# A change to a kernel

A Trainium2 kernel in raw Bass. Each change is traced through the code before it is run; then its result is given, and at the end why.

## The inputs

The reference program's inputs, by name, type and shape:

~~~text
L0_attn_x: float32 [32, 256, 128]
L0_attn_Wq: float32 [128, 128]
L0_attn_bq: float32 [128]
L0_attn_Wk: float32 [128, 128]
L0_attn_bk: float32 [128]
L0_attn_Wv: float32 [128, 128]
L0_attn_bv: float32 [128]
L0_attn_Wo: float32 [128, 128]
L0_attn_bo: float32 [128]
L0_attn_prior_lambda: float32 []
L0_ffn_gate_w: float32 [12, 128]
L0_ffn_expert_bias: float32 [12]
L0_ffn_w1: float32 [8, 256, 128]
L0_ffn_w2: float32 [8, 128, 256]
~~~

## The kernel

This version passes the check below. Parts that the changes do not touch are left out, as marked.

~~~python
from contextlib import ExitStack
import concourse.bass as bass
from concourse import mybir
F32 = mybir.dt.float32
F32R = mybir.dt.float32r
BF16 = mybir.dt.bfloat16
I32 = mybir.dt.int32
ALU = mybir.AluOpType
ACT = mybir.ActivationFunctionType
AX = mybir.AxisListType
P = 128
def wait(eng, sem, value):
    if not (isinstance(value, int) and value <= 0):
        eng.wait_ge(sem, value)
# ... lines 15 to 21 left out
def build(nc, x, wq, bq, wk, bk, wv, bv, wo, bo, lam, gate, ebias, w1, w2, ident, tri, prior, out, reach):
    N, D = x.shape
    E = gate.shape[1]
    FE = w1.shape[1] // 256
    L = prior.shape[0]
# ... lines 27 to 35 left out
    DENSE = (1, 7)
# ... lines 37 to 40 left out
    TS = max(n for _, n in SEG)
    GS = 256
    groups = [FE * n * P // GS if q in DENSE else (2 * n * P + FE * (GS - 1)) // GS for q, (_, n) in enumerate(SEG)]
# ... lines 44 to 64 left out
    ROUTED = [q for q in range(NSEG) if q not in DENSE]
# ... lines 66 to 68 left out
    chunks = [(n + 3) // 4 for n in tiles]
# ... lines 70 to 74 left out
    _, DE = counted(DENSE, [n // 2 for n in tiles])
    LB, _ = counted(DENSE, chunks)
    K0 = through(chunks)
    KB, KE = counted(ROUTED, chunks)
    H0 = through((n + 7) // 8 for n in tiles)
    OFF = [tiles[0] if q == 1 else 0 for q in range(NSEG)]
    def chunk(q, k):
        return 4 * k, min(4 * k + 4, tiles[q])
# ... lines 83 to 88 left out
    def added(b, step, q, t0, t1, each=1):
        for i, t in enumerate(range(t0, t1)):
# ... lines 91 to 96 left out
    for j in range(9):
        added(17 + j, 0, 3, 2 * j, 2 * j + 2)
    added(25, 2, 3, 18, 20)
    added(26, 0, 3, 20, 24)
    added(30, 0, 4, 12, 14)
    added(31, 0, 4, 14, 22)
    added(32, 0, 4, 22, 24)
    def plan(nxt):
        if not nxt:
            return {}
        nk = chunks[nxt]
# ... lines 108 to 118 stand in the diff
            for i, g in enumerate(groups_at):
                plans.setdefault(g, []).append((what, i))
        return plans
    BESIDE = 9
    def landed(q):
        return sum(32 * tiles[i] for i in ROUTED[NTH[q] % 2:NTH[q] + 1:2])
    assert D == P and FE * 256 == w1.shape[1] and KT == 2 and G * J == H and E == 12 and FE == 8
    ROOM = {q: (CAP[q], NTH[q] % 2) for q in ROUTED}
    xg_all = {(n, i): nc.dram_tensor(f"xg{n}_{i}", (n * GS, 2 * D), BF16).ap() for n, i in sorted(set(ROOM.values()))}
    yg_all = {(n, i): nc.dram_tensor(f"yg{n}_{i}", (n * GS + 16, D), F32).ap() for n, i in sorted(set(ROOM.values()))}
    kq_kept = nc.dram_tensor("kq_kept", (P, 4, L), BF16).ap()
    PARTS = {room: {ROOM[3]: 2, ROOM[4]: 5}.get(room, 1) for room in ROOM.values()}
    xg = {q: xg_all[ROOM[q]] for q in ROUTED}
    yg = {q: yg_all[ROOM[q]] for q in ROUTED}
    with ExitStack() as ctx:
        def sb(name, shape, dt=F32):
            return ctx.enter_context(nc.sbuf_tensor(name, shape, dt))
        def sem(name):
            return ctx.enter_context(nc.semaphore(name))
        x_all = sb("x_all", [P, TILES * D])
        big = sb("big", [P, 2 * YB * D])
        w1_f = big[:, 0:FE * 256].rearrange("p (e f) -> p e f", f=256)
        y_back = big[:].rearrange("p (t c d) -> p t c d", c=2, d=D)
# ... lines 142 to 147 stand in the diff
        tri_f = sb("tri_f", [P, P])
        tri_h = sb("tri_h", [P, P], BF16)
        ones_h = sb("ones_h", [P, P], BF16)
        zeros = sb("zeros", [P, 2 * D], BF16)
        rank = sb("rank", [P, E])
        first_slot = sb("first_slot", [P, NG])
        neg_half = sb("neg_half", [P, TS])
        stats = sb("stats", [P, TS, 6])
        meanvar = sb("meanvar", [P, TS, 2])
        var_eps = sb("var_eps", [P, TS])
# ... lines 158 to 160 left out
        xt_f = sb("xt_f", [P, 2, 4 * P])
        logits = sb("logits", [P, TS, E])
        masked = sb("masked", [P, TS, E])
        eq = sb("eq", [P, TS, E])
        ranked = sb("ranked", [P, TS, E])
# ... lines 166 to 169 left out
        hot0 = sb("hot0", [P, TS, E])
        hot1 = sb("hot1", [P, TS, E])
        chosen = sb("chosen", [P, TS * E], BF16)
# ... lines 173 to 175 left out
        ND = max(tiles[q] for q in DENSE)
        mix = sb("mix", [P, ND, E])
# ... lines 178 to 191 left out
        base = sb("base", [P, E])
        slot_e = logits
# ... lines 194 to 238 left out
        bias_parts = sb("bias_parts", [P, 3, D], BF16)
        three_rows = sb("three_rows", [P, P], BF16)
        banks = ctx.enter_context(nc.psum_tensor("banks", [P, 8, 512], F32))
        x_in = [sem(f"x_in{s}") for s in range(HALF)]
        consts_in, w1_in, w2_in, gate_in, attn_in = (
            sem("consts_in"), sem("w1_in"), sem("w2_in"), sem("gate_in"), sem("attn_in"))
        zero_in = {k: sem(f"zero_in{k[0]}_{k[1]}") for k in xg_all}
        out_stored = sem("out_stored")
        pool_set, dve_set, pool_split, ffn_ready, tri_ready, attn_ready, attn_pool_ready = (
            sem("pool_set"), sem("dve_set"), sem("pool_split"), sem("ffn_ready"), sem("tri_ready"), sem("attn_ready"),
# ... lines 249 to 258 stand in the diff
            "up_done h_ready down_done y_ready").split()}
        scattered = [sem(f"scattered{i}") for i in range(2)]
        cols_in = [sem(f"cols_in{i}") for i in range(RX // 2)]
        y_out = [sem(f"y_out{i}") for i in range(RY // 2)]
        gathered = [sem(f"gathered{t}") for t in range(YB)]
        kq_in = [sem(f"kq_in{i}") for i in range(2)]
        kq_out = sem("kq_out")
        combined, dense_added = sem("combined"), sem("dense_added")
        A = {n: sem(f"a_{n}") for n in (
            "stats_done var_ready rstd_ready rstd_step norm_step xn_ready xn_turned xt_hi_ready xt_ready "
            "kq_done kq_hi_ready kq_ready v_done v_ready "
# ... lines 270 to 275 left out
        def tile_cols(t, n=1):
            return x_all[:, bass.ds(t * D, n * D)]
        block = ctx.enter_context(nc.Block())
        @block.sync
        def _(sp):
# ... lines 281 to 285 left out
            def clear(n, i, part=0):
                rows = xg_all[n, i].rearrange("(n p) c -> p n c", p=P)
                k = 2 * n // PARTS[n, i]
                sp.dma_start(rows[:, part * k:part * k + k, :], bc(zeros[:], 1, k)).then_inc(zero_in[n, i], 16)
# ... lines 290 to 293 left out
            sp.dma_start(ident_f[:], ident).then_inc(consts_in, 16)
            sp.dma_start(tri_f[:], tri).then_inc(consts_in, 16)
            sp.dma_start(gate_t[:], gate).then_inc(gate_in, 16)
            sp.dma_start(ebias_b[:], ebias.broadcast_to([P, E])).then_inc(gate_in, 16)
# ... lines 298 to 324 left out
            def store_y(q, g):
# ... lines 326 to 331 left out
                rows = yg[q][g * GS:(g + both) * GS, :]
                sp.dma_start(rows.rearrange("(a p j) d -> p a (j d)", a=both, p=P),
                             y_rows[:, m % RY:m % RY + both].rearrange("p a j d -> p a (j d)")
                             ).then_inc(y_out[m // 2 % (RY // 2)], 16)
            def store_out(q):
                t0, nt = SEG[q]
                if q in DENSE:
# ... lines 339 to 356 left out
            def keep_rows(b):
# ... lines 358 to 360 left out
                for part, rows in enumerate((kq_hi, kq_lo)):
                    sp.dma_start(kq_kept[:, 2 * part:2 * part + 2, :], rows[:]).then_inc(kq_out, 16)
# ... lines 363 to 399 left out
        U, Y, GR, GD, TF = (0, 1), (2, 3), 4, 5, 7
        ST, MX, PV, M = (0, 1), (2, 3, 4), 5, (6, 7)
        def MB(b):
            return PV if b < 2 else M[0]
        RB, RK = 6, 0
        @block.tensor
        def _(pe):
            def turn_tokens(q, k):
                m = K0[q] + k
                wait(pe, R["xn_ready"], m + 1)
                wait(pe, R["xtf_ready"], m)
                t0, t1 = chunk(q, k)
# ... lines 412 to 418 stand in the diff
                    wait(pe, R["ranks_read"], NTH[q])
                if q == 7:
# ... lines 421 to 429 stand in the diff
                if q == 0:
                    pe.wait_ge(tri_ready, 1)
                pe.matmul(banks[:, RB, RK:RK + nt * E], tri_h[:], chosen[:, 0:nt * E], start=True, stop=False,
                          skip_group_check=True)
                for k in range(1, nt + 1):
                    mm = pe.matmul(banks[:, RB, RK + k * E:RK + (nt + 1) * E], ones_h[:],
                                   chosen[:, 0:(nt + 1 - k) * E], start=False, stop=k == nt, skip_group_check=True)
                mm.then_inc(R["ranked_done"], 1)
            def route(q):
# ... lines 439 to 448 stand in the diff
                count_ranks(q)
                if q == 0:
                    pe.wait_ge(ffn_ready, 1)
                    dense_up(1, 0)
                    dense_up(1, 1)
            def load_owners(q, g):
                n = min(8, groups[q] - g)
                return nc.values_load_multi_w_load_instructions(
                    owner[0:1, q % 4, g:g + n], engines=[pe.engine], min_val=0, max_val=(FE - 1) * WE,
                    skip_runtime_bounds_check_because="owner is min(FE - 1) times WE")[1]
            def up(q, g, e):
# ... lines 460 to 463 left out
                hi, lo = (x_cols[:, m // 2 % (RX // 2), part, bass.ts(m % 2, GS)] for part in range(2))
                first_layer(n, hi, lo, e)
            def first_layer(n, hi, lo, e):
                for c in range(2):
                    o = banks[:, U[n % 2], bass.ts(c, GS)]
                    w_hi = w_all[:, bass.ds(e + c * P, P)]
                    w_lo = w_all[:, bass.ds(e + 256 + c * P, P)]
                    pe.matmul(o, w_hi, hi, start=True, stop=False)
                    pe.matmul(o, w_hi, lo, start=False, stop=False)
                    mm = pe.matmul(o, w_lo, hi, start=False, stop=True)
                mm.then_inc(C["up_done"], 1)
            def dense_up(q, g):
# ... lines 476 to 479 left out
                first_layer(n, xd_hi[:, bass.ts(g // FE, GS)], xd_lo[:, bass.ts(g // FE, GS)], g % FE * WE)
            def dense_down(q, g):
                down(q, g, g % FE * WE)
            def dense_experts(q, begun=0, nxt=None):
                for g in range(groups[q] + 2):
                    if begun <= g < groups[q]:
                        dense_up(q, g)
                    if q == 1 and g == 2:
                        pe.wait_ge(w2_in, 16)
                    if g >= 2:
                        dense_down(q, g - 2)
# ... lines 491 to 497 stand in the diff
                m = g + (EB[q] if q not in DENSE else EE[6] if q == 7 else 0)
                if g % 2 == 0:
                    wait(pe, C["y_ready"], n - 2 if g else n - 1)
                for c in range(2):
                    w = w_all[:, bass.ds(e + 512 + 2 * c * P, 2 * P)].bitcast(F32)
                    for j in range(2):
                        o = banks[:, Y[m // 2 % 2], bass.ts(2 * (m % 2) + j, P)]
                        mm = pe.matmul(o, h_f[:, n % 4, bass.ds(c * GS + j * P, P)], w, start=c == 0 and j == 0,
                                       stop=c == 1, skip_group_check=True)
                mm.then_inc(C["down_done"], 1)
# ... lines 508 to 510 left out
            def experts(q, nxt=None, b=None, held=None):
                ng = groups[q]
                at = plan(nxt)
                begun = 0 if held is None else 2
                held = held or first_owners(q)
                for g in range(ng + 2):
                    if begun <= g < ng:
                        up(q, g, held[g])
                    if g == 1 and b is not None:
                        banks_left(b)
                    if g % 8 == 7 and g + 1 < ng:
                        held.update(zip(range(g + 1, g + 9), load_owners(q, g + 1)))
                    if 2 <= g < ng + 2:
                        down(q, g - 2, held.pop(g - 2))
                    for what, i in at.get(g, ()):
# ... lines 526 to 531 stand in the diff
                    if q == 0 and g == 1:
                        turn_tokens_of(0)
                    if q == 0 and g == 6:
                        count_ranks(2)
                    if q == 0 and g == 11:
                        pe.wait_ge(attn_pool_ready, 1)
                        pe.wait_ge(bias_ready, 1)
                        project(0)
                    if q == 0 and g == 12:
                        pe.wait_ge(R["xtf_ready"], K0[3])
                        values(0)
# ... lines 543 to 547 left out
                pe.wait_ge(A["max_done"], 16 * b + 10 if b < NBATCH else 16 * b)
                wait(pe, A["ot_ready"], b - 1)
                wait(pe, A["shift_ready"], 2 * b + 1 if b < NBATCH else 2 * b)
                wait(pe, A["x_added"], b - 1)
            def banks_back(q, nxt=None):
                pe.wait_ge(C["h_ready"], GE[q])
                pe.wait_ge(C["y_ready"], GE[q])
                if nxt:
                    pe.wait_ge(R["xtf_ready"], K0[nxt + 1])
                    pe.wait_ge(R["ranks_read"], NTH[nxt] + 1)
            pe.wait_ge(zeros_ready, 1)
# ... lines 559 to 565 stand in the diff
                wait(pe, A["x_added"], b - 3)
                for t in range(KT):
                    mm = pe.transpose(banks[:, MB(b), bass.ts(t, P)], a_xn[:, t, :], ident_f[:])
                mm.then_inc(A["xn_turned"], 1)
            def project(b):
                wait(pe, A["xt_ready"], b + 1)
                for which, w_hi, w_lo in ((0, wq_hi, wq_lo), (1, wk_hi, wk_lo)):
                    o = banks[:, MB(b), bass.ts(which, L)]
                    pe.matmul(o, w_hi[:], a_xt_hi[:], start=True, stop=False)
                    pe.matmul(o, w_hi[:], a_xt_lo[:], start=False, stop=False)
                    pe.matmul(o.rearrange("p (t c) -> p t c", t=KT), bias_parts[:, which, :], bc(three_rows[:], 1, KT),
                              start=False, stop=False)
                    mm = pe.matmul(o, w_lo[:], a_xt_hi[:], start=False, stop=True)
                mm.then_inc(A["kq_done"], 1)
            def values(b):
                wait(pe, A["xt_ready"], b + 1)
                wait(pe, A["shift_ready"], 2 * b - 1)
                for t in range(KT):
                    o = banks[:, M[1], bass.ts(t, P)]
                    pe.matmul(o, a_xt_hi[:, bass.ts(t, P)], wv_hi[:], start=True, stop=False)
                    pe.matmul(o, a_xt_hi[:, bass.ts(t, P)], wv_lo[:], start=False, stop=False)
                    mm = pe.matmul(o, a_xt_lo[:, bass.ts(t, P)], wv_hi[:], start=False, stop=True)
                mm.then_inc(A["v_done"], 1)
            def raw_half(rb, par, v, k):
                gp, qt, j = raw_tile(v)
                r, g = 32 * j, 2 * gp + k
                return pe.matmul(banks[:, MX[(16 * rb + v) % 3], bass.ts(k, L)],
                                 q_in[r:r + 32, par, g, bass.ts(qt, P)], k_op[r:r + 32, par, g, :],
                                 start=k == 0, stop=True, skip_group_check=True)
            def score_half(b, par, u, k):
                gp, kt, j = u // 8, u % 8 // 4, u % 4
                r, g = 32 * j, 2 * gp + k
                return pe.matmul(banks[:, ST[u % 2], bass.ts(k, L)], k_op[r:r + 32, par, g, bass.ts(kt, P)],
# ... lines 599 to 614 left out
            def add_band(bank, tile, r):
# ... lines 616 to 618 left out
                return pe.matmul(banks[32 * r:32 * r + 32, bank, :].rearrange("p (k c) -> p k c", k=2)[:, :, c0:c1],
                                 thirds[:], bc(band_parts[:, first:first + c1 - c0], 1, 2),
                                 start=False, stop=True, skip_group_check=True)
            def prior_to_scores(b, u0):
                for u in (u0, u0 + 1):
                    for r in range(4):
                        mm = add_band(ST[u % 2], u % 8 // 4, r)
                    mm.then_inc(A["st_done"], 1)
            def prior_to_raws(rb, v0):
                for v in (v0, v0 + 1):
                    for r in range(4):
                        mm = add_band(MX[(16 * rb + v) % 3], raw_tile(v)[1], r)
                    mm.then_inc(A["raw_done"], 1)
            def weighted(b, par, w):
# ... lines 633 to 639 left out
                for j in range(J):
                    v = v_op[:, par, kt, J * k + j].rearrange("p s c -> p (s c)")[:, bass.ds(16 * gp, 32)]
                    mm = pe.matmul(banks[32 * j:32 * j + 32, PV, bass.ts(k, L)], v,
                                   probs[:, w // 2 % 2, j, bass.ts(k, L)],
                                   start=w == 0, stop=gp == 1 and kt == 1, skip_group_check=True)
                mm.then_inc(A["pv_done"], 1)
            def turn_cols(b, par, gp):
                wait(pe, A["cols_ready"], 2 * b + gp + 1)
                o = banks[:, M[1], :].bitcast(BF16)
                for k in range(2):
                    for qt in range(KT):
                        mm = pe.transpose(o[:, bass.ts(2 * k + qt, P)],
                                          max_cols[:, gp, k, qt].rearrange("p j c -> p (j c)"), ident_h[:])
                mm.then_inc(A["cols_turned"], 1)
            def turn(b, par, ahead=True, main=True, behind=True, then=None, held=None):
                nxt = 1 - par
                for s in range(8):
# ... lines 657 to 686 left out
                    if s == 4:
                        if main:
                            weighted(b, par, 2)
                        if behind:
# ... lines 691 to 693 left out
                            for qt in range(KT):
                                for k in range(2):
                                    mm = pe.transpose(banks[:, M[1], bass.ts(2 * qt + k, P)],
                                                      ot_sb[:, k, bass.ts(qt, P)], ident_f[:])
                            mm.then_inc(A["ot_turned"], 1)
                    if s == 5:
                        if main:
                            weighted(b, par, 3)
                        if behind:
                            wait(pe, A["o_ready"], b)
                            for t in range(KT):
                                mm = pe.transpose(banks[:, M[1], bass.ts(t, P)], o_n[:, t, :], ident_f[:])
                            mm.then_inc(A["on_turned"], 1)
                    if s == 6:
                        if main:
                            weighted(b, par, 4)
                        if behind:
# ... lines 711 to 713 left out
                            for t in range(KT):
                                o = banks[:, M[0], bass.ts(t, P)]
                                pe.matmul(o, three_rows[:], bias_parts[:, 2, :], start=True, stop=False)
                                mm = pe.matmul(o, o_t[:, bass.ts(t, P)], wstage[:, 3, :], start=False, stop=True)
                            mm.then_inc(A["proj_done"], 1)
# ... lines 719 to 734 left out
            turn(-1, 1, main=False, behind=False)
            turn(0, 0, behind=False)
            held = None
            for b in range(1, NBATCH):
                if b in PHASES:
                    q, nxt = PHASES[b]
                    experts(q, nxt, b, held)
                    banks_back(q, nxt)
                then = PHASES.get(b + 1, (None,))[0]
                held = first_owners(then) if then else None
                turn(b, b % 2, ahead=b < NBATCH - 1, then=then, held=held)
            turn(NBATCH, 0, ahead=False, main=False)
            experts(6, 7)
            dense_experts(7)
        @block.scalar
        def _(act):
# ... lines 751 to 757 stand in the diff
                t0, t1 = chunk(q, k)
                turned = banks[:, TF, 0:(t1 - t0) * P]
                if q not in DENSE:
                    act.activation(xt_f[:, m % 2, 0:(t1 - t0) * P], turned, ACT.Copy).then_inc(R["xtf_ready"], 1)
                    return
                if q == 7:
# ... lines 764 to 769 stand in the diff
                nt = SEG[q][1]
                act.activation(tanh_gap[:, 0:nt], gap[:, 0:nt], ACT.Tanh, scale=0.5).then_inc(R["tanh_ready"], 1)
# ... lines 772 to 779 stand in the diff
                xt = tile_cols(SEG[q][0] + t)
                act.activation(xt, xt, ACT.Identity, bias=z_bias[:, q % 2, t:t + 1],
                               scale=z_scale[:, q % 2, t:t + 1]).then_inc(R["zero_added"], 1)
            def by_parity(ap, slots=False):
                return ap.rearrange("p (c s j) -> p c j s" if slots else "p (c j s) -> p c j s", c=2, j=2)
            def silu(q, g):
                n = GB[q] + g
                wait(act, C["up_done"], n + 1)
                wait(act, C["down_done"], n - 3)
                u, f = banks[:, U[n % 2], :], h_f[:, n % 4, :]
                if q not in DENSE:
                    u, f = by_parity(u, True), by_parity(f)
                act.activation(f, u, ACT.Silu).then_inc(C["h_ready"], 1)
            def dense_experts(q, zero=(), nxt=None):
                for g in range(groups[q] + 2):
                    if g < groups[q]:
                        silu(q, g)
                    if g == 0 and q == 1:
                        weigh(1)
                    if g == 2 and q == 1:
                        for t in range(tiles[1]):
                            add_zero_expert(1, t)
                    if g >= 3:
                        for i in zero[2 * g - 6:2 * g - 4]:
# ... lines 804 to 809 stand in the diff
                if g % 2 == 0 and g + 1 < groups[q]:
                    return
                both = g % 2 + 1
                wait(act, C["down_done"], n + 1)
                wait(act, y_out[m // 2 % (RY // 2)], 16 * (m // RY))
                first = m - g % 2
                act.activation(y_rows[:, first % RY:first % RY + both].rearrange("p a j d -> p (a j d)"),
                               banks[:, Y[m // 2 % 2], 0:both * GS], ACT.Copy).then_inc(C["y_ready"], both)
            def experts(q, nxt=None, zero=()):
                ng = groups[q]
                at = plan(nxt)
                for g in range(ng + 2):
                    if g < ng:
                        silu(q, g)
                    if 13 <= g:
                        for i in zero[g - 13:g - 12]:
                            add_zero_expert(*i)
                    if 2 <= g < ng + 2:
                        take_y(q, g - 2)
# ... lines 829 to 834 stand in the diff
                        token_cols_of(0)
                    if q == 0 and g == 5:
                        weigh(2)
                    if q == 0 and g == 11:
                        act.wait_ge(attn_ready, 1)
                        high_part(0)
                    if q == 0 and g == 14:
                        token_cols_of(1)
                    if q == 0 and g == 16:
                        high_part(1)
            wv4 = w_all[:].rearrange("p (e c) -> p e c", c=WE)
            def high_weights():
                act.wait_ge(w1_in, 16)
                act.activation(wv4[:, :, 0:256], w1_f, ACT.Copy).then_inc(high_ready, 1)
            high_weights()
            route(0)
            def token_cols_of(b):
                wait(act, A["xn_turned"], b + 1)
                wait(act, A["v_done"], b)
                act.activation(a_xt_hi[:], banks[:, MB(b), 0:L], ACT.Copy).then_inc(A["xt_hi_ready"], 1)
            def high_part(b):
                wait(act, A["kq_done"], b + 1)
                wait(act, kq_out, 32 * b)
                act.activation(kq_hi[:].rearrange("p w c -> p (w c)"), banks[:, MB(b), :],
                               ACT.Copy).then_inc(A["kq_hi_ready"], 1)
            def turn(b, par, ahead=True, main=True, behind=True, zero=None):
                for s in range(8):
                    if s == 2 and behind:
                        wait(act, A["pv_done"], 8 * b)
                        wait(act, A["ot_turned"], b - 1)
                        act.activation(ot_sb[:].rearrange("p k c -> p (k c)"),
                                       banks[:, PV, :], ACT.Copy).then_inc(A["ot_ready"], 1)
                    for u in (2 * s, 2 * s + 1):
                        if main:
# ... lines 869 to 871 left out
                            act.activation(probs[:, four % 2, u % 4, :], banks[:, ST[u % 2], :],
                                           ACT.Exp).then_inc(A["exp_done"], 1)
                    if zero:
                        q, t0, t1 = zero
                        for t in range(t0 + s * (t1 - t0) // 8, t0 + (s + 1) * (t1 - t0) // 8):
# ... lines 877 to 881 left out
                    if s == 5 and behind:
                        wait(act, A["on_turned"], b)
                        wait(act, A["proj_done"], b - 1)
                        act.activation(o_t[:], banks[:, M[1], 0:L], ACT.Copy).then_inc(A["o_ready2"], 1)
            dense_experts(1, [(0, t) for t in range(tiles[0])], 2)
            experts(0)
            turn(-1, 1, main=False, behind=False, zero=ZERO[-1])
            turn(0, 0, behind=False)
            for b in range(1, NBATCH):
                if b in PHASES:
                    experts(*PHASES[b])
                turn(b, b % 2, ahead=b < NBATCH - 1, zero=ZERO.get(b))
            turn(NBATCH, 0, ahead=False, main=False)
            experts(6, 7, [(7, t) for t in range(tiles[7])])
            dense_experts(7)
# ... lines 897 to 902 stand in the diff
            pool.memset(base[:], FAR)
            pool.memset(ones_h[:], 1.0)
            pool.iota(first_slot[:], pattern=[[GS, NG]], base=0, channel_multiplier=0,
                      allow_small_or_imprecise_dtypes=True)
            pool.iota(rank[:], pattern=[[-1, E]], base=E, channel_multiplier=0,
                      allow_small_or_imprecise_dtypes=True).then_inc(pool_set, 1)
            pool.memset(neg_half[:], -0.5)
            pool.memset(q_in[:], 0.0).then_inc(pool_set, 1)
            pool.memset(max_cols[:], 0.0)
# ... lines 912 to 917 stand in the diff
                pool.tensor_scalar(var_eps[:, half], meanvar[:, half, 1], EPS, 1.0, ALU.add,
                                   ALU.mult).then_inc(R["eps_added"], 1)
                pool.wait_ge(R["eps_added"], H0[q] + h + 1)
                pool.tensor_tensor(rstd[:, half], var_eps[:, half], neg_half[:, half],
                                   ALU.pow).then_inc(R["rstd_done"], 1)
            def token_root_all(q):
                nh = (SEG[q][1] + 7) // 8
                pool.wait_ge(R["aggr_done"], H0[q] + nh)
                whole = slice(OFF[q], OFF[q] + SEG[q][1])
                pool.tensor_scalar(var_eps[:, whole], meanvar[:, whole, 1], EPS, 1.0, ALU.add,
                                   ALU.mult).then_inc(R["eps_added"], nh)
                pool.wait_ge(R["eps_added"], H0[q] + nh)
                pool.tensor_tensor(rstd[:, whole], var_eps[:, whole], neg_half[:, whole],
                                   ALU.pow).then_inc(R["rstd_done"], nh)
# ... lines 932 to 937 left out
            def scatter_rows(q, t0, t1, paced=None):
                if t0 == 0:
                    pool.wait_ge(R["split_done"], KE[q])
# ... lines 941 to 944 left out
                for t in range(t0, t1):
                    for c in range(2):
                        pace(paced, c)
                        pool.indirect_dma_start(
                            xg[q], bass.IndirectOffsetOnAxis(slots[:, q % 4, c, t:t + 1], 0),
                            xs[:, NTH[q] % 2, t, :], None, bounds_check=CAP[q] * GS - 1,
                            oob_is_err=False).then_inc(scattered[NTH[q] % 2], 16)
            def gather_rows(q, t0, t1, paced=None):
# ... lines 953 to 955 left out
                wait(pool, combined, TB[q] + t1 - YB)
                for t in range(t0, t1):
                    for c in range(2):
                        pace(paced, c)
                        i = (TB[q] + t) % YB
                        pool.indirect_dma_start(
                            y_back[:, i, c, :], None, yg[q],
                            bass.IndirectOffsetOnAxis(slots[:, q % 4, c, t:t + 1], 0)).then_inc(gathered[i], 16)
# ... lines 964 to 977 left out
            def root(S, b, n, ve, rs, mv):
# ... lines 979 to 982 left out
                wait(pool, S["xn_ready"], b)
                pool.tensor_tensor(rs[:], ve[:], neg_half[:, 0:n], ALU.pow).then_inc(S["rstd_ready"], 1)
            def norm_apply(S, b, tile0, n, mv, rs, dst):
                wait(pool, S["var_ready"], b + 1)
                wait(pool, S["xn_turned"], b)
# ... lines 988 to 991 left out
                pool.tensor_tensor(dst[:], dst[:], bc(rs[:], 2, D), ALU.mult).then_inc(S["xn_ready"], 1)
# ... lines 993 to 997 left out
            def spread(rows, q, t0, t1, b, steps, first=0):
                n = 2 * (t1 - t0)
                normed = b + (first > 5)
                for t in range(t0, t1):
                    at = [first + (2 * (t - t0) + c) * steps // n for c in range(2)]
                    if normed * 8 + 6 <= b * 8 + at[0] and normed + 3 < NBATCH:
                        batch_norm(normed + 3)
                        normed += 1
                    same = at[0] == at[1]
                    counts = [16 * b + 2 * at[0] + (1 if same else 2), 16 * b + 2 * at[1] + 2]
                    rows(q, t, t + 1, (A["st_done"], *counts))
                if normed * 8 + 6 <= b * 8 + first + steps and normed + 3 < NBATCH:
                    batch_norm(normed + 3)
            def beside_block(rows, q, t0, t1, block, done="y_ready", root=None, over=None):
                n = 2 * (t1 - t0)
                g0, ng = over or (1, groups[block])
                halves = list(range((SEG[root][1] + 7) // 8)) if root else []
                for i, t in enumerate(range(t0, t1)):
# ... lines 1016 to 1018 left out
                    rows(q, t, t + 1, (C[done], GB[block] + after[0], GB[block] + after[1]))
# ... lines 1020 to 1033 left out
            for b, t0, t1 in ((0, 9, 12), (1, 12, 16), (2, 16, 20)):
                spread(gather_rows, 0, 4 + 2 * b, 6 + 2 * b, b, 4)
                spread(scatter_rows, 2, t0, t1, b, 4, 4)
# ... lines 1037 to 1041 left out
            for b in range(4, 15):
                t1 = t0 + (3 if b in (6, 10) else 2)
                spread(gather_rows, 2, 2 * b - 8, 2 * b - 6, b, 4)
                spread(scatter_rows, 3, t0, t1, b, 4, 4)
                t0 = t1
# ... lines 1047 to 1050 left out
            for b in range(16, 24):
                t1 = t0 + 4 - b % 2
                spread(gather_rows, 3, 2 * b - 32, 2 * b - 30, b, 4)
                spread(scatter_rows, 4, t0, t1, b, 4, 4)
                t0 = t1
# ... lines 1056 to 1075 left out
        def _(dve):
            def norm_stats(S, b, tile0, n, st, mv):
                q = next(i for i in range(HALF) if SEG[i][0] <= tile0 < SEG[i][0] + tiles[i])
                if q in DENSE:
# ... lines 1080 to 1082 left out
                wait(dve, S["stats_done"], b)
                for t in range(n):
                    i = dve.bn_stats(st[:, t, :], tile_cols(tile0 + t))
                i.then_inc(S["stats_done"], 1)
            def norm_moments(S, b, n, st, mv):
                wait(dve, S["stats_done"], b + 1)
                wait(dve, S["xn_ready"], b)
# ... lines 1090 to 1098 left out
            def token_stats(q, k):
# ... lines 1100 to 1104 left out
                for t in range(*chunk(q, k)):
                    i = dve.bn_stats(stats[:, OFF[q] + t, :], tile_cols(t0 + t))
                i.then_inc(R["stats_done"], 1)
            def token_moments(q, h):
                dve.wait_ge(R["stats_done"], min(K0[q] + 2 * h + 2, K0[q + 1]))
                wait(dve, R["xn_ready"], 0 if q == 1 else K0[q])
                for t in range(OFF[q] + 8 * h, OFF[q] + min(8 * h + 8, SEG[q][1])):
                    i = dve.bn_aggr(meanvar[:, t, :], stats[:, t, :])
                i.then_inc(R["aggr_done"], 1)
            def token_rows(q, k):
                dve.wait_ge(R["rstd_done"], H0[q] + k // 2 + 1)
                wait(dve, R["xn_turned"], 0 if q == 1 else K0[q] + max(0, k + 1 - XB // 4))
                for t in range(*chunk(q, k)):
# ... lines 1118 to 1120 left out
                i.then_inc(R["xn_ready"], 1)
            def token_split(q, k):
                if NTH[q] >= 2:
                    dve.wait_ge(scattered[NTH[q] % 2], landed(ROUTED[NTH[q] - 2]))
                dve.wait_ge(R["xn_ready"], K0[q] + k + 1)
                t0, t1 = chunk(q, k)
                four, r0 = slice(t0, t1), (OFF[q] + t0) % XB
                dve.tensor_copy(xs[:, NTH[q] % 2, four, 0:D], xn[:, r0:r0 + t1 - t0, :]).then_inc(R["hi_done"], 1)
                dve.wait_ge(R["hi_done"], KB[q] + k + 1)
                dve.tensor_tensor(xs[:, NTH[q] % 2, four, D:2 * D], xn[:, r0:r0 + t1 - t0, :], xs[:, NTH[q] % 2, four, 0:D],
                                  ALU.subtract).then_inc(R["split_done"], 1)
# ... lines 1132 to 1134 left out
            def best_expert(q):
                nt = SEG[q][1]
                dve.wait_ge(R["gate_done"], K0[q + 1])
                link(dve.tensor_tensor(logits[:, 0:nt], banks[:, GD if q in DENSE else GR, 0:nt * E].rearrange("p (t e) -> p t e", e=E),
                                       bc(ebias_b[:], 1, nt), ALU.add))
                link(dve.tensor_reduce(top0[:, 0:nt], logits[:, 0:nt], AX.X, ALU.max))
                link(dve.tensor_tensor(eq[:, 0:nt], logits[:, 0:nt], bc(top0[:, 0:nt], 2, E), ALU.is_equal))
            def best_once(q):
# ... lines 1143 to 1145 left out
                link(dve.tensor_tensor(hot0[:, 0:nt], bc(rank[:], 1, nt), bc(first0[:, 0:nt], 2, E), ALU.is_equal))
# ... lines 1147 to 1149 left out
            def next_expert(q):
                nt = SEG[q][1]
                link(dve.scalar_tensor_tensor(masked[:, 0:nt], hot0[:, 0:nt], LOWEST, logits[:, 0:nt], ALU.mult, ALU.add))
# ... lines 1153 to 1155 left out
            def next_once(q):
                nt = SEG[q][1]
                link(dve.tensor_tensor(eq[:, 0:nt], masked[:, 0:nt], bc(top1[:, 0:nt], 2, E), ALU.is_equal))
                link(dve.tensor_tensor(ranked[:, 0:nt], eq[:, 0:nt], bc(rank[:], 1, nt), ALU.mult))
                link(dve.tensor_reduce(first1[:, 0:nt], ranked[:, 0:nt], AX.X, ALU.max))
                link(dve.tensor_tensor(hot1[:, 0:nt], bc(rank[:], 1, nt), bc(first1[:, 0:nt], 2, E), ALU.is_equal))
                if q in DENSE:
                    return
                wait(dve, R["ranked_done"], NTH[q])
                dve.tensor_tensor(chosen[:, 0:nt * E].rearrange("p (t e) -> p t e", e=E), hot0[:, 0:nt], hot1[:, 0:nt],
# ... lines 1166 to 1169 left out
            def weights(q):
# ... lines 1171 to 1176 left out
                dve.scalar_tensor_tensor(z0[:, 0:nt], first0[:, 0:nt], float(E - FE), wts[:, q % 4, 0, 0:nt], ALU.is_le, ALU.mult)
                link(dve.scalar_tensor_tensor(z1[:, 0:nt], first1[:, 0:nt], float(E - FE), wts[:, q % 4, 1, 0:nt],
# ... lines 1179 to 1185 left out
            def expert_bases(q):
                nt = SEG[q][1]
                dve.wait_ge(R["ranked_done"], NTH[q] + 1)
                counts = banks[:, RB, RK + nt * E:RK + nt * E + FE]
# ... lines 1190 to 1198 left out
            def slot_owners(q):
# ... lines 1200 to 1203 left out
                dve.tensor_tensor(slot_e[:, 0:nt], banks[:, RB, RK:RK + nt * E].rearrange("p (t e) -> p t e", e=E),
# ... lines 1205 to 1218 left out
            def all_moments(q):
                for k in range(chunks[q]):
                    token_stats(q, k)
                    if k % 2 == 1 or k == chunks[q] - 1:
                        token_moments(q, k // 2)
            def all_rows(q):
                for k in range(chunks[q]):
# ... lines 1226 to 1230 left out
            def all_splits(q):
                for k in range(chunks[q]):
# ... lines 1233 to 1238 left out
            def dense_low(q, k):
                t0, t1 = chunk(q, k)
                m = K0[q] + k
                dve.wait_ge(R["xtf_ready"], m + 1)
                dve.tensor_tensor(xd_lo[:, t0 * P:t1 * P], xt_f[:, m % 2, 0:(t1 - t0) * P], xd_hi[:, t0 * P:t1 * P],
                                  ALU.subtract).then_inc(R["low_ready"], 1)
            def mixture(q):
                nt = tiles[q]
                dve.tensor_tensor(pick0[:, 0:nt], hot0[:, 0:nt], bc(wts[:, q % 4, 0, 0:nt], 2, E), ALU.mult)
                link(dve.tensor_tensor(pick1[:, 0:nt], hot1[:, 0:nt], bc(wts[:, q % 4, 1, 0:nt], 2, E), ALU.mult))
                dve.tensor_tensor(mix[:, 0:nt], pick0[:, 0:nt], pick1[:, 0:nt], ALU.add).then_inc(R["mix_ready"], 1)
                dve.wait_ge(R["mix_ready"], DENSE.index(q) + 1)
            def dense_sums(q, g):
# ... lines 1252 to 1256 left out
                for i in range(2):
                    for j in range(2):
                        t = g // FE * 2 + j
                        xt = tile_cols(SEG[q][0] + t)
                        y = dve.scalar_tensor_tensor(xt, banks[:, Y[m // 2 % 2], bass.ts(2 * i + j, P)],
# ... lines 1262 to 1268 left out
            def dense_experts(q, nxt=None):
                after = {p: ((5, 12 + p),) for p in range(8)}
                after.update((p, ((6, p - 8),)) for p in range(8, 12))
                for g in range(groups[q] + 3):
                    if nxt and BESIDE - 1 <= g < BESIDE + chunks[nxt] - 1:
                        k = g - BESIDE + 1
                        if k >= 4:
                            token_split(nxt, k - 4)
                            dve.wait_ge(R["split_done"], KB[nxt] + k - 3)
# ... lines 1278 to 1295 left out
            def experts(q, nxt=None):
                ng = groups[q]
                at = plan(nxt)
                between = (2, 3, 4, 5, 8, 11, 12, 13, 14, 15, 16, 17)
                fine = nxt in (3, 4, 5, 6)
                for g in range(max(ng, *at, 0) + 1):
                    for what, i in at.get(g, ()):
                        if what == "stats":
                            token_stats(nxt, i)
                        if what == "moments":
                            token_moments(nxt, i)
                        if what == "norm":
                            token_norm(nxt, i)
                        if what == "rows":
                            token_rows(nxt, i)
                        if what == "split":
                            token_split(nxt, i)
                        if what == "first" and not fine:
                            first_choice(nxt)
                        if what == "first" and fine:
                            (best_expert, best_once)[i](nxt)
                        if what == "second" and not fine:
                            second_choice(nxt)
                        if what == "second" and fine:
                            (next_expert, next_once)[i](nxt)
                        if what == "weights":
                            weights(nxt)
                        if what == "bases":
                            expert_bases(nxt)
                        if what == "slots" and not fine:
                            token_slots(nxt)
                        if what == "slots" and fine:
                            (slot_owners, slot_picks)[i](nxt)
                        if what == "low":
                            dense_low(nxt, i)
                        if what == "mix":
# ... lines 1332 to 1344 left out
            def key_constants():
                iv = ident_f[:].rearrange("p (j c) -> p j c", c=32)
# ... lines 1347 to 1349 left out
            def bias_constants():
                done(dve.tensor_reduce(thirds_f[:], ident_f[0:96, :].rearrange("p (j c) -> p c j", c=32), AX.X, ALU.add))
# ... lines 1352 to 1374 left out
            def maxima(b, v):
# ... lines 1376 to 1379 left out
                dve.tensor_reduce(row_max[:, gp, :, qt, j], banks[:, MX[(16 * b + v) % 3], :].rearrange("p (k c) -> p k c", k=2),
# ... lines 1381 to 1390 left out
            def merge(b, par, gp):
# ... lines 1392 to 1395 left out
                dve.tensor_tensor(q_op[:, two, :].rearrange("p g c -> p (g c)"),
                                  banks[:, M[1], :].bitcast(BF16)[:, 0:2 * L],
                                  q_in[:, par, two, :].rearrange("p g c -> p (g c)"), ALU.add).then_inc(A["shift_ready"], 1)
            def take_values(b):
                wait(dve, A["v_done"], b + 1)
                dve.tensor_tensor(v_op[:, b % 2, :, :, 0:3:2, 0:HD],
                                  banks[:, M[1], 0:KT * D].rearrange("p (t h s d) -> p t h s d", t=KT, s=2, d=HD),
                                  bc(bv_b[:].rearrange("p (h s d) -> p h s d", s=2, d=HD), 1, KT),
                                  ALU.add).then_inc(A["v_ready"], 1)
            def token_low(b):
                wait(dve, A["xt_hi_ready"], b + 1)
                dve.tensor_tensor(a_xt_lo[:], banks[:, MB(b), 0:L], a_xt_hi[:], ALU.subtract).then_inc(A["xt_ready"], 1)
            def low_part_of(b):
                wait(dve, A["kq_hi_ready"], b + 1)
                dve.tensor_tensor(kq_lo[:].rearrange("p w c -> p (w c)"), banks[:, MB(b), :],
                                  kq_hi[:].rearrange("p w c -> p (w c)"), ALU.subtract).then_inc(A["kq_ready"], 1)
            def turn(b, par, ahead=True, main=True, behind=True):
                nxt = 1 - par
                for s in range(8):
# ... lines 1415 to 1434 left out
                    if s == 4 and behind:
                        wait(dve, A["ot_turned"], b)
                        wait(dve, A["on_turned"], b - 1)
                        ov = banks[:, M[1], :].rearrange("p (q h c) -> p q h c", q=KT, c=16)
# ... lines 1439 to 1451 left out
                    if s == 7 and behind:
# ... lines 1453 to 1455 left out
                        dve.tensor_tensor(xt, banks[:, M[0], 0:KT * D], xt,
# ... lines 1457 to 1465 left out
            dve.wait_ge(gate_in, 32)
            dve.wait_ge(pool_set, 2)
            dve.tensor_copy(ident_h[:], ident_f[:])
# ... lines 1469 to 1498 left out
            turn(-1, 1, main=False, behind=False)
            turn(0, 0, behind=False)
            for b in range(1, NBATCH):
                if b in PHASES:
                    experts(*PHASES[b])
                turn(b, b % 2, ahead=b < NBATCH - 1)
            turn(NBATCH, 0, ahead=False, main=False)
# ... lines 1506 to 1509 left out
def kernel(**inputs):
# ... lines 1511 to 1516 left out
    B, L, D = x.shape
# ... lines 1518 to 1528 left out
    arrays = {
# ... lines 1530 to 1535 left out
        "gate": f32("L0_ffn_gate_w").T,
# ... lines 1537 to 1552 left out
~~~

## The check

Each version is built for the chip and then run in the instruction-level simulator with its race detector on. The run must end, and the outputs must be finite and agree with the reference within bounds. A version can fail by a data race, a semaphore race, a deadlock, NaN or inf, wrong values, a read of memory that it has not written, or a refusal by the build. The simulator fills memory that was never written with NaN and refuses most reads of bytes that still belong to an earlier tile.

## Change 1, to the kernel above

~~~diff
--- before.py
+++ after.py
@@ -108,11 +108,12 @@
         at = {"stats": range(nk), "moments": [min(2 * h + 1, nk - 1) for h in range((nk + 1) // 2)],
               "rows": [3 + 2 * k for k in range(nk)], "split": [4 + 2 * k for k in range(nk)],
               "turn": [6 + 2 * k for k in range(nk)], "gate": [7 + 2 * k for k in range(nk)],
+              "logits": [8 + 2 * k for k in range(nk)],
               "first": (2 * nk + 6, 2 * nk + 7), "second": (2 * nk + 8, 2 * nk + 9),
               "ranks": (2 * nk + 11,), "weigh": (2 * nk + 11,), "weights": (2 * nk + 11,), "bases": (2 * nk + 12,),
               "slots": (2 * nk + 13, 2 * nk + 14)}
         if nxt in DENSE:
-            at = {"stats": (0, 0), "moments": (0,), "rows": (3, 4), "turn": (5, 6), "gate": (6, 7), "low": (7, 8),
+            at = {"stats": (0, 0), "moments": (0,), "rows": (3, 4), "turn": (5, 6), "gate": (6, 7), "logits": (7, 8), "low": (7, 8),
                   "first": (8,), "second": (9,), "weigh": (10,), "weights": (11,), "mix": (12,)}
         plans = {}
         for what, groups_at in at.items():
@@ -142,6 +143,8 @@
         probs = sb("probs", [P, 2, J, 2 * L])
         w_all = sb("w_all", [P, FE * WE], BF16)
         gate_t = sb("gate_t", [P, E])
+        gate_p = sb("gate_p", [P, 32])
+        lines = sb("lines", [P, 2, P])
         ebias_b = sb("ebias_b", [P, E])
         ident_f = sb("ident_f", [P, P])
         ident_h = sb("ident_h", [P, P], BF16)
@@ -249,10 +252,11 @@
             sem("attn_pool_ready"))
         high_ready = sem("high_ready")
         zeros_ready = sem("zeros_ready")
+        gate_ready = sem("gate_ready")
         bias_ready = sem("bias_ready")
         waits_met = sem("waits_met")
         R = {n: sem(f"r_{n}") for n in (
-            "stats_done aggr_done eps_added rstd_done xn_ready xn_turned xtf_ready gate_done hi_done split_done "
+            "stats_done aggr_done eps_added rstd_done xn_ready xn_turned xtf_ready lines_done lines_ready gate_done hi_done split_done "
             "step gap_ready tanh_ready weights_ready chosen_ready ranked_done ranks_read "
             "owners_ready slots_ready zero_ready zero_added low_ready mix_ready").split()}
         C = {n: sem(f"c_{n}") for n in (
@@ -412,7 +416,7 @@
                 for t in range(t1 - t0):
                     mm = pe.transpose(banks[:, TF, bass.ts(t, P)], xn[:, (OFF[q] + t0 + t) % XB, :], ident_f[:])
                 mm.then_inc(R["xn_turned"], 1)
-            def gate_logits(q, k):
+            def gate_lines(q, k):
                 m = K0[q] + k
                 wait(pe, R["xtf_ready"], m + 1)
                 if k == 0 and q not in DENSE:
@@ -421,9 +425,17 @@
                     pe.wait_ge(A["ot_ready"], NBATCH)
                 t0, t1 = chunk(q, k)
                 for t in range(t1 - t0):
-                    mm = pe.matmul(banks[:, GD if q in DENSE else GR, bass.ts(t0 + t, E)], xt_f[:, m % 2, bass.ts(t, P)], gate_t[:],
-                                   start=True, stop=True)
-                mm.then_inc(R["gate_done"], 1)
+                    mm = pe.matmul(banks[32 * t:32 * t + 32, GD if q in DENSE else GR, 3 * P:4 * P], gate_p[:],
+                                   xt_f[:, m % 2, bass.ts(t, P)], start=True, stop=True)
+                mm.then_inc(R["lines_done"], 1)
+            def gate_logits(q, k):
+                m = K0[q] + k
+                wait(pe, R["lines_ready"], m + 1)
+                t0, t1 = chunk(q, k)
+                n = t1 - t0
+                picked = ident_f[0:32 * n, 0:32 * n].rearrange("p (t e) -> p t e", e=32)[:, :, 0:E]
+                pe.matmul(banks[:, GD if q in DENSE else GR, t0 * E:t1 * E].rearrange("p (t e) -> p t e", e=E),
+                          lines[0:32 * n, m % 2, :], picked, start=True, stop=True).then_inc(R["gate_done"], 1)
             def count_ranks(q):
                 nt = SEG[q][1]
                 wait(pe, R["chosen_ready"], NTH[q] + 1)
@@ -439,10 +451,16 @@
                 nk = chunks[q]
                 for k in range(nk):
                     turn_tokens(q, k)
+                    if k >= 2:
+                        gate_logits(q, k - 2)
                     if k >= 1:
-                        gate_logits(q, k - 1)
+                        gate_lines(q, k - 1)
                 if q == 0:
                     turn_tokens(1, 0)
+                gate_logits(q, nk - 2)
+                gate_lines(q, nk - 1)
+                if q == 0:
+                    gate_lines(1, 0)
                 gate_logits(q, nk - 1)
                 if q == 0:
                     gate_logits(1, 0)
@@ -491,7 +509,9 @@
                     if nxt and BESIDE <= g < BESIDE + chunks[nxt]:
                         turn_tokens(nxt, g - BESIDE)
                     if nxt and BESIDE < g <= BESIDE + chunks[nxt]:
-                        gate_logits(nxt, g - BESIDE - 1)
+                        gate_lines(nxt, g - BESIDE - 1)
+                    if nxt and BESIDE + 1 < g <= BESIDE + chunks[nxt] + 1:
+                        gate_logits(nxt, g - BESIDE - 2)
             def down(q, g, e):
                 n = GB[q] + g
                 wait(pe, C["h_ready"], n + 1)
@@ -526,6 +546,8 @@
                         if what == "turn":
                             turn_tokens(nxt, i)
                         if what == "gate":
+                            gate_lines(nxt, i)
+                        if what == "logits":
                             gate_logits(nxt, i)
                         if what == "ranks":
                             count_ranks(nxt)
@@ -559,7 +581,7 @@
             for _ in range(80):
                 pe.matmul(banks[:, U[0], 0:2 * D], zeros[:, 0:P], zeros[:], start=True, stop=True)
             pe.wait_ge(consts_in, 32)
-            pe.wait_ge(gate_in, 32)
+            pe.wait_ge(gate_ready, 1)
             def turn_tokens_of(b):
                 wait(pe, A["xn_ready"], b + 1)
                 wait(pe, A["kq_ready"], b)
@@ -751,7 +773,7 @@
             def token_cols(q, k):
                 m = K0[q] + k
                 wait(act, R["xn_turned"], m + 1)
-                wait(act, R["gate_done"], m - 1)
+                wait(act, R["lines_done"], m - 1)
                 read = [d for d in DENSE if K0[d] <= m - 2 < K0[d + 1]]
                 if read:
                     act.wait_ge(R["low_ready"], LB[read[0]] + m - 1 - K0[read[0]])
@@ -764,6 +786,13 @@
                     act.wait_ge(C["up_done"], GE[1])
                 act.activation(xt_f[:, m % 2, 0:(t1 - t0) * P], turned, ACT.Copy)
                 act.activation(xd_hi[:, t0 * P:t1 * P], turned, ACT.Copy).then_inc(R["xtf_ready"], 1)
+            def token_lines(q, k):
+                m = K0[q] + k
+                wait(act, R["lines_done"], m + 1)
+                wait(act, R["gate_done"], m - 1)
+                n = 32 * (chunk(q, k)[1] - chunk(q, k)[0])
+                act.activation(lines[0:n, m % 2, :], banks[0:n, GD if q in DENSE else GR, 3 * P:4 * P],
+                               ACT.Copy).then_inc(R["lines_ready"], 1)
             def weigh(q):
                 wait(act, R["gap_ready"], q + 1)
                 wait(act, R["weights_ready"], q)
@@ -772,8 +801,13 @@
             def route(q):
                 for k in range(chunks[q]):
                     token_cols(q, k)
+                    if k >= 1:
+                        token_lines(q, k - 1)
                 if q == 0:
                     token_cols(1, 0)
+                token_lines(q, chunks[q] - 1)
+                if q == 0:
+                    token_lines(1, 0)
                 weigh(q)
             def add_zero_expert(q, t):
                 wait(act, R["zero_ready"], q + 1)
@@ -804,6 +838,8 @@
                             add_zero_expert(*i)
                     if nxt and BESIDE <= g < BESIDE + chunks[nxt]:
                         token_cols(nxt, g - BESIDE)
+                    if nxt and BESIDE < g <= BESIDE + chunks[nxt]:
+                        token_lines(nxt, g - BESIDE - 1)
             def take_y(q, g):
                 n = GB[q] + g
                 m = EB[q] + g
@@ -829,6 +865,8 @@
                     for what, i in at.get(g, ()):
                         if what == "turn":
                             token_cols(nxt, i)
+                        if what == "gate":
+                            token_lines(nxt, i)
                         if what == "weigh":
                             weigh(nxt)
                     if q == 0 and g == 1:
@@ -897,6 +935,7 @@
         @block.gpsimd
         def _(pool):
             pool.memset(zeros[:], 0.0).then_inc(zeros_ready, 1)
+            pool.memset(gate_p[:], 0.0)
             pool.memset(scan0[:], 0.0)
             pool.memset(scan1[:], 0.0)
             pool.memset(scan2[:], 0.0)
@@ -912,6 +951,8 @@
             pool.memset(v_op[:], 0.0).then_inc(pool_set, 1)
             pool.wait_ge(pool_set, 3)
             pool.memset(v_op[:, :, :, :, 0:3:2, HD:HD + 1], 1.0)
+            pool.wait_ge(gate_in, 32)
+            pool.tensor_copy(gate_p[:, 0:E], gate_t[:]).then_inc(gate_ready, 1)
             def token_root(q, h):
                 pool.wait_ge(R["aggr_done"], H0[q] + h + 1)
                 half = slice(OFF[q] + 8 * h, OFF[q] + min(8 * h + 8, SEG[q][1]))
~~~

### Trace

1. The diff, in order.
 - `plan`: adds "logits" one group after "gate", at 8+2k for routed segments and at (7, 8) for a dense one.
 - SBUF: adds `gate_p` [P, 32] and `lines` [P, 2, P] in F32, 1152 bytes a partition.
 - Semaphores: adds `gate_ready`, `lines_done`, `lines_ready`.
 - PE: `gate_lines` writes columns 384:512 of bank GR=4 or GD=5, one 32-partition quadrant per tile. `gate_logits` reads `lines` and writes columns t0*E:t1*E of the same bank.
 - PE callers: `route`, `dense_experts`, `experts`; the start-up wait becomes `gate_ready`.
 - ACT: `token_cols` now waits on `lines_done`; `token_lines` copies the bank to `lines`; its callers are `route`, `dense_experts`, `experts`.
 - Pool: memset of `gate_p`, a wait on `gate_in`, a copy of the gate columns.

2. Operands. For `gate_lines`, lhsT is `gate_p` [128, 32] and rhs is one tile of `xt_f` [128, 128], giving [32, 128] at partition 32t, a legal column tile position. For `gate_logits`, lhsT is `lines[0:32n]` with M=128, and the moving side is [32n, n, 12] picked from the identity, giving [128, n*12]. Row 32t+e selects tile t, expert e, so the values are the wanted logits. Columns 12 to 31 of `gate_p` are zero, so the unpicked rows of `lines` are finite zeros.

3. Do the lines overlap the logits in the bank? Segment 4 has 28 tiles, whose logits end at column 336, below 384. `start=True` for the lines clears the written bits of the bank in those quadrants; the Trainium skill's PSUM page says only bits are cleared, not data, and nothing accumulates across these groups. Earlier logits stay intact.

4. Who fills `gate_p`? Pool does `pool.memset(gate_p[:], 0.0)` and later `pool.tensor_copy(gate_p[:, 0:E], gate_t[:]).then_inc(gate_ready, 1)`, after `gate_in` reaches 32. Each Q7 core serves its own 16 partitions in both instructions, and `pool.wait_ge(pool_set, 3)` between them, whose increments come from Pool instructions after the memset, orders the copy behind it. PE waits for `gate_ready` before any routing. This closes.

5. The single bank region for lines: is it safe in `route`? The PE order at trip k is turn(k), gate_logits(k-2), gate_lines(k-1). At k=2 it runs gate_logits(0), which waits `lines_ready` ≥ 1, and only then gate_lines(1). So ACT has finished copying chunk 0 before the region is rewritten. At the tail, gate_logits(nk-2) comes before gate_lines(nk-1), and gate_lines(1, 0) uses bank 5 while ACT reads bank 4. ACT's token_lines(k) waits `lines_done` for chunk k, which on PE follows logits(k-2) or later writes. `route` holds.

6. The two slots of `lines` and `xt_f`. `token_lines` at m waits `gate_done` ≥ m-1, so the logits of m-2 have read slot m%2. `token_cols` waits `lines_done` ≥ m-1, so the lines matmul of m-2 has read its `xt_f` slot. Both close.

7. `experts` with a routed next segment. Lines of chunk k fall at group 7+2k, logits at 8+2k, lines of k+1 at 9+2k. The logits, with their wait on `lines_ready`, always stand between two lines writes. This closes.

8. `dense_experts(1, ..., 2)` on PE. Inside one trip the printed order is turn_tokens(g-9), then `gate_lines(nxt, g - BESIDE - 1)`, then `gate_logits(nxt, g - BESIDE - 2)`. Segment 2 has tiles up to index 19 scattered, hence at least 5 chunks. At g=10 PE runs turn(1) and lines(0). At g=11 it runs turn(2), lines(1), and only after that logits(0). The order is the reverse of `route`.
 Question: does anything make lines(1) wait for ACT's token_lines(0)?

9. ACT at g=10 runs silu(10), then `token_cols(nxt, 1)`, then `token_lines(nxt, 0)`. PE's lines(1) has `wait(pe, R["xtf_ready"], m + 1)` with m=K0[2]+1; that increment comes from token_cols(2, 1), issued before token_lines(2, 0). The k==0 wait on `ranks_read` does not apply to chunk 1.

10. Other waits on PE before lines(1) at g=11.
 - dense_down(1, 9) waits `h_ready` for silu(9), issued on ACT at g=9, ahead of the copy. Its `y_ready` wait applies to even groups only, and down(1, 8) at g=10 stands before lines(0) in the PE queue, so it cannot depend on a copy that waits for lines(0).
 - turn_tokens(2, 2) waits `xn_ready`, made by DVE, and `xtf_ready` ≥ K0[2]+2, which is token_cols(2, 1) again. The printed DVE norm path waits on `rstd_done` and `xn_turned`, not on `lines_ready`.
 - dense_up(1, 11) has its waits left out; the two-slot U bank needs silu(9), issued before the copy.
 The first PE wait on `lines_ready` for chunk 0 is the one in logits(0), after the overwrite.

11. The consequence. ACT's read of bank 4, columns 384:512, partitions 0 to 127 for chunk 0 and PE's write of the same bytes for chunk 1 have no order. The same bank and quadrants are touched by two engines, which the Trainium skill calls a PSUM collision. If the write came first, chunk 0 would also get chunk 1's logits.

12. `experts(6, 7)`. The dict order puts "gate" before "logits". At g=7 PE runs gate_lines(7, 1), then gate_logits(7, 0). ACT at g=6 runs token_cols(7, 1), then token_lines(7, 0). The same hole appears in bank 5.

13. Deadlock check: lines(0) at g=10 needs token_cols(0) only; token_lines(0) needs lines(0); logits(0) needs token_lines(0). No cycle arises.

14. Weighing. The operands, slots and initial writes close; growth is small. The unordered write over a region still to be read, in the first dense phase and again before segment 7, rests on printed lines. The forecast is a data race over the PSUM bank, reported before any value comparison.

Verdict before the run: it fails with a data race (chance of passing: 5 in 100).

### Result

The version failed with a data race.

~~~text
PsumBankConflict: PSUM bank conflict (core 0): PE WRITE(banks) and the earlier Activation READ(banks) both use PSUM bank 4, partitions 0-31, and nothing orders them: the earlier instruction is Activation instruction #42 and engine PE is only synchronized with Activation instructions through #41.
Prior Instruction I-21465 : ACT Activation wait:S[r_gate_done]>=3 out=[dt.float32@lines_set:[[256, 128], [1, 128]]] in=[dt.float32@banks_set+2432:[[4096, 128], [1, 128]], 0, 1, 0] func=ActivationFunctionType.Copy  update:S[r_lines_ready]++1
Current Instruction I-1191 :  PE Matmult wait:S[r_xtf_ready]>=6 out=[dt.float32@banks_set+2432:[[4096, 32], [1, 128]]] in=[dt.float32@xt_f_set+512:[[1024, 128], [1, 128]], dt.float32@gate_p_set:[[32, 128], [1, 32]]] start_tensor_calc=True stop_tensor_calc=True tile_size=(128, 32) tile_position=(0, 0) 
~~~

## Trying a fix

Steps 8 to 11 found it: the PE write waits `r_xtf_ready`>=6, so m=5; Activation #42 waits `r_gate_done`>=3, so m=4, both at offset 2432, bank 4. Each logits call, which waits `lines_ready`, must precede the next lines call, also for step 12's bank 5.

~~~diff
--- before.py
+++ after.py
@@ -114,5 +114,5 @@
               "slots": (2 * nk + 13, 2 * nk + 14)}
         if nxt in DENSE:
-            at = {"stats": (0, 0), "moments": (0,), "rows": (3, 4), "turn": (5, 6), "gate": (6, 7), "logits": (7, 8), "low": (7, 8),
+            at = {"stats": (0, 0), "moments": (0,), "rows": (3, 4), "turn": (5, 6), "logits": (7, 8), "gate": (6, 7), "low": (7, 8),
                   "first": (8,), "second": (9,), "weigh": (10,), "weights": (11,), "mix": (12,)}
         plans = {}
@@ -509,8 +509,8 @@
                     if nxt and BESIDE <= g < BESIDE + chunks[nxt]:
                         turn_tokens(nxt, g - BESIDE)
+                    if nxt and BESIDE + 1 < g <= BESIDE + chunks[nxt] + 1:
+                        gate_logits(nxt, g - BESIDE - 2)
                     if nxt and BESIDE < g <= BESIDE + chunks[nxt]:
                         gate_lines(nxt, g - BESIDE - 1)
-                    if nxt and BESIDE + 1 < g <= BESIDE + chunks[nxt] + 1:
-                        gate_logits(nxt, g - BESIDE - 2)
             def down(q, g, e):
                 n = GB[q] + g
~~~

In both phases PE now meets the `lines_ready` wait of chunk k before it writes the lines of chunk k+1. The copy it waits for stands one group earlier on ACT and needs only earlier PE work, so no cycle shows. The last logits keep their groups. What remains is a fault hidden behind the first race, in left-out lines of DVE's dense loop or in the numbers; both look less likely than a pass. Chance of passing: 85 in 100.

The patched version passed the check.

The pass confirms that the reordered calls remove the reported race; the patched version was not run on a chip. It cures the fault. PE now waits for ACT's copy of one chunk before it writes the lines of the next. No run tested the key swap alone. "Each logits call" is too strong: in `route`, `gate_lines(1, 0)` safely precedes the last logits in another bank. "Needs only earlier PE work" is false: `token_cols` ahead of the copy waits on DVE's `low_ready`.

## Why change 1 failed

The deciding rule is that two engines may not use one PSUM bank and quadrant without an order between them. The Trainium skill's PSUM page says the hardware does not arbitrate: an overlap raises an error and a colliding read mostly returns wrong data, so a run on the chip can go wrong too. Before the change each chunk had its own columns, and ACT did not read the gate logits.

The trace in hindsight. Steps 8 to 11 decided it, and the groups 10 and 11, the 336 columns and the semaphore thresholds agree with the code. One statement is too strong: step 13 says that lines(0) needs token_cols(0) only, yet for k == 0 of a routed segment `gate_lines` also has `wait(pe, R["ranks_read"], NTH[q])`; `gate_logits` had that wait before the change, and the verdict does not rest on it. Step 10 rested partly on left-out lines: the waits of `dense_up` were assumed to need only silu(9). The message settles that no such wait orders the pair. Step 12's second hole, in bank 5 before segment 7, stands in the printed code, but no run shows it. The patched version does not have it, because of the swapped keys.

To carry over. When a change sends every chunk through one PSUM region that another engine copies out, check in each caller that the producer waits for the previous copy before its next write; here `route` and the routed `experts` plan kept that order and the dense paths did not.
